# A change to a kernel

A Trainium2 kernel in raw Bass. Each change is traced through the code before it is run; then its result is given, and at the end why.

## The inputs

From the reference program:

~~~python
kernel_name = 'mk_decoder_postln_d1_seqx_r4_e5bc86'
~~~

The reference program's inputs, by name, type and shape:

~~~text
x: float32 [4, 512, 512]
ctx_1024: float32 [4, 512, 256]
L0_attn_wq: float32 [512, 2048]
L0_attn_wk: float32 [512, 2048]
L0_attn_wv: float32 [512, 2048]
L0_attn_conv_q_w: float32 [2048, 4]
L0_attn_conv_k_w: float32 [2048, 4]
L0_attn_conv_v_w: float32 [2048, 4]
L0_attn_A_log: float32 [16]
L0_attn_dt_bias: float32 [2048]
L0_attn_proxy_w: float32 [128, 128]
L0_attn_unc_w: float32 [512, 64]
L0_attn_head_embed: float32 [16, 4]
L0_attn_mlp_w1: float32 [8, 32]
L0_attn_mlp_b1: float32 [32]
L0_attn_mlp_w2: float32 [32, 32]
L0_attn_mlp_b2: float32 [32]
L0_attn_bb_w: float32 [32]
L0_attn_bb_b: float32 [1]
L0_attn_bd_w: float32 [32]
L0_attn_bd_b: float32 [1]
L0_attn_lam_w: float32 [32]
L0_attn_lam_b: float32 [1]
L0_attn_ab_w: float32 [32]
L0_attn_ab_b: float32 [1]
L0_attn_ad_w: float32 [32]
L0_attn_ad_b: float32 [1]
L0_attn_g1_w: float32 [512, 128]
L0_attn_g2_w: float32 [128, 2048]
L0_attn_g2_b: float32 [2048]
L0_attn_onorm_w: float32 [128]
L0_attn_wo: float32 [2048, 512]
L0_xattn_in_proj_w: float32 [512, 256]
L0_xattn_conv_w: float32 [512, 4]
L0_xattn_conv_b: float32 [512]
L0_xattn_x_proj_w: float32 [48, 512]
L0_xattn_dt_proj_w: float32 [512, 16]
L0_xattn_dt_proj_b: float32 [512]
L0_xattn_A_log: float32 [512, 16]
L0_xattn_D: float32 [512]
L0_ffn_Wg: float32 [1408, 512]
L0_ffn_Wu: float32 [1408, 512]
L0_ffn_Wd: float32 [512, 1408]
L0_ffn_Wr: float32 [8, 512]
L0_ffn_Ag: float32 [8, 16, 512]
L0_ffn_Bg: float32 [8, 1408, 16]
L0_ffn_Au: float32 [8, 16, 512]
L0_ffn_Bu: float32 [8, 1408, 16]
L0_ffn_Ad: float32 [8, 16, 1408]
L0_ffn_Bd: float32 [8, 512, 16]
~~~

## The kernel

This version passes the check below. Parts that the changes do not touch are left out, as marked.

~~~python
import math
from contextlib import ExitStack
import concourse.bass as bass
from concourse import mybir
F32 = mybir.dt.float32
I32 = mybir.dt.int32
ALU = mybir.AluOpType
ACT = mybir.ActivationFunctionType
AX_X = mybir.AxisListType.X
P = 128
B, T, D = 4, 512, 512
DC = D // P
TT = T // P
# ... lines 14 to 18 left out
LEVELS = 7
DI, DS, DR, CTX = 512, 16, 16, 256
ET = DI // P
DFF, E, R = 1408, 8, 16
# ... lines 23 to 26 left out
def spread(ap, shape):
    return ap.broadcast_to(shape)
# ... lines 29 to 31 left out
PAIRS = 2 * TT
# ... lines 33 to 35 left out
BW = 32
# ... lines 37 to 50 left out
    at, n = PAIRS * sum(P >> k for k in range(1, level)), TT * (P >> level)
# ... lines 52 to 75 left out
def attn_stage(nc, io):
    with ExitStack() as ctx:
        def sb(name, shape, dt=F32):
            return ctx.enter_context(nc.sbuf_tensor("a_" + name, shape, dt))
        spent = io.setdefault("spent", [])
        def sem(name):
            spent.append(ctx.enter_context(nc.semaphore("a_" + name)))
            return spent[-1]
        pb = ctx.enter_context(nc.psum_tensor("a_pb", [P, 8, 512], F32))
        sum_w = sb("sum_w", [P, P + SUMS])
        ident = sum_w[:, 0:P]
# ... lines 87 to 132 left out
        rows = sb("rows", [P, 6, T])
# ... lines 134 to 162 left out
        cols = o_out[:, 1, 0:12 * B * TT].rearrange("p (q i) -> p q i", q=12)
# ... lines 164 to 201 left out
        taps_ready, tapped, convolved, silued = sem("taps_ready"), sem("tapped"), sem("convolved"), sem("silued")
# ... lines 203 to 231 left out
        const_in, zeroed, soft, bias_sum, bias_kept = (
            sem("const_in"), sem("zeroed"), sem("soft"), sem("bias_sum"), sem("bias_kept"))
        logits, shifted, exped, summed, logged, ent_ready = (
            sem("logits"), sem("shifted"), sem("exped"), sem("summed"), sem("logged"), sem("ent_ready"))
# ... lines 236 to 253 left out
        with nc.Block() as block:
# ... lines 255 to 330 left out
            def _(pe):
# ... lines 332 to 349 left out
                def products(s, level):
# ... lines 351 to 369 left out
                    for i in range(PAIRS):
                        rate, c = divmod(i, TT)
                        if level < FINE:
                            for g in range(BLOCKS):
                                at = slice(c * P + g * BW, c * P + (g + 1) * BW)
# ... lines 375 to 515 left out
                def gram_kq(s):
                    pe.wait_ge(silued, s.due(2, 3, P_Q + 1))
                    pe.wait_ge(vh_squared, s.due(2, 1, 1))
                    for t in range(TT):
                        for g in range(BLOCKS):
                            at = slice(t * P + g * BW, t * P + (g + 1) * BW)
# ... lines 522 to 757 left out
            def _(act):
                def tap(s, ahead, i):
# ... lines 760 to 762 left out
                    nc.scalar.activation(acc[:, i], pb[:, V_BANK if i == P_V else KQ_BANK], ACT.Copy,
                                         scale=taps[:, i, 3:4]).then_inc(tapped, 1)
# ... lines 765 to 799 left out
                def scale_r0(s):
# ... lines 801 to 803 left out
                    for rate in (SLOW, FAST):
                        last = nc.scalar.activation(r_sb[:, rate], v_tok[:, s.ring(-1, 4), 0], ACT.Copy,
                                                    scale=beta_v[:, s.ring(-1, 4), rate, 0:1])
# ... lines 807 to 825 left out
                def scale_o(s):
                    act.wait_ge(rroot_ready, s.due(-3, 1, 1))
                    need(act, o_turned, s.due(-3, 1, 0))
                    for t in range(TT):
                        last = nc.scalar.activation(o_even[:, t], o_tok[:, s.ring(-3, 4), t], ACT.Copy,
                                                    scale=o_squares[:, 2, t:t + 1])
# ... lines 832 to 858 left out
                def tanh_gate(s):
# ... lines 860 to 863 left out
                    nc.scalar.activation(gate[:], pb[:, KQ_BANK], ACT.Tanh, scale=0.5,
                                         bias=g2_half[:]).then_inc(gate_ready, 1)
# ... lines 866 to 920 left out
                def exp_tot(s):
# ... lines 922 to 925 left out
                    nc.scalar.activation(tot[:, s.ring(1, 2)], amp_sums[:], ACT.Exp,
                                         scale=decay[:]).then_inc(tot_ready, 1)
# ... lines 928 to 937 left out
                def ssm_first(step):
                    v_bank = pb[:, V_BANK]
                    if step < ET:
                        act.wait_ge(first_projected, step + 1)
                        nc.scalar.activation(first_tap[:, step], v_bank, ACT.Copy,
                                             scale=first_cols[:, step, 3:4]).then_inc(first_tapped, 1)
                    elif step == FIRST_U:
                        for et in range(ET):
                            act.wait_ge(first_convolved, et + 1)
                            nc.scalar.activation(first_u[:, et], first_tap[:, et], ACT.Silu,
                                                 bias=first_cols[:, et, 4:5]).then_inc(first_u_ready, 1)
# ... lines 949 to 957 left out
                    else:
                        et = step - FIRST_DT
                        act.wait_ge(first_dt_sum, et + 1)
                        bias = first_cols[:, et, 5:6]
# ... lines 962 to 967 left out
                def log_sum(count):
                    tiles = (HEAD_TILES, REST_TILES)[count - 1]
                    act.wait_ge(summed, count)
                    nc.scalar.activation(cols[:, 2, tiles], cols[:, 1, tiles], ACT.Ln).then_inc(logged, 1)
                def keep_bias():
                    act.wait_ge(bias_sum, 1)
                    act.wait_ge(zeroed, 1)
                    nc.scalar.activation(head_cols[:, 0:H, C_BIAS1], hop[:, 0:H], ACT.Identity,
                                         bias=small[:, 4:5]).then_inc(bias_kept, 1)
                    act.wait_ge(bias_kept, 1)
                def keep_g(b):
                    act.wait_ge(g1_sum, b + 1)
                    nc.scalar.copy(g_t[:, b * T:(b + 1) * T], pb[:, (RU, KT_S)[b % 2]]).then_inc(g1_kept, 1)
# ... lines 981 to 1119 left out
                nc.scalar.activation(cols[:, 10], cols[:, 10], ACT.Ln, bias=1.0).then_inc(soft, 1)
# ... lines 1121 to 1123 left out
            def _(dve):
# ... lines 1125 to 1127 left out
                def convolve(s, ahead, i, d):
                    if d == 1:
                        dve.wait_ge(tapped, s.due(ahead, 3, i + 1))
# ... lines 1131 to 1135 left out
                    last.then_inc(convolved if d == 3 else tap_added, 1)
                    if d == 3 and s.batch(ahead) == B - 1:
                        dve.wait_ge(convolved, s.due(ahead, 3, i + 1))
# ... lines 1139 to 1310 left out
                def sum_widths(count):
                    tiles = (HEAD_TILES, REST_TILES)[count - 1]
                    dve.wait_ge(exped, count)
                    nc.vector.tensor_reduce(cols[:, 1, tiles], lgs[:, 1, tiles], AX_X, ALU.add).then_inc(summed, 1)
# ... lines 1315 to 1321 left out
                def entropy(count):
# ... lines 1323 to 1326 left out
                    nc.vector.tensor_scalar(ent[:, tiles], cols[:, 3, tiles], LN_BINS_INV, None, ALU.mult).then_inc(ent_ready, 1)
# ... lines 1328 to 1463 left out
                dve.wait_ge(soft, 1)
# ... lines 1465 to 1469 left out
            def _(pool):
# ... lines 1471 to 1570 left out
                def slot(s):
                    late = s.at(-1)
# ... lines 1573 to 1593 left out
def norm_deviation(act, stats, eps_col, var_ready, dev_ready, due):
    act.wait_ge(var_ready, due)
    act.activation(stats[:, :, 6:7], stats[:, :, 7:8], ACT.Sqrt, bias=eps_col[:]).then_inc(dev_ready, 1)
# ... lines 1597 to 1609 left out
        last = dve.tensor_scalar(out[:, i], sums[:, i], stats[:, i, 8:9], stats[:, i, 6:7],
                                 ALU.subtract, ALU.mult)
    return last
def ssm_block_stage(nc, io):
    with ExitStack() as ctx:
        def sb(name, shape):
            return ctx.enter_context(nc.sbuf_tensor("m_" + name, shape, F32))
        def ps(name, shape):
# ... lines 1618 to 1624 stand in the diff
        onorm = sb("onorm", [P, 2])
        ctx_t = io["soon"][:, 0:4 * T].rearrange("p (q k t) -> p q k t", q=2, k=2)
        w_in = io["soon"][:, 4 * T:].rearrange("p (k d) -> p k d", k=2)
        x2_t_0 = io["soon"][:, 0:4 * T].rearrange("p (k t) -> p k t", k=DC)
        a_gu = io["soon"][:, 4 * T:].rearrange("p (s k r) -> p s k r", s=2, k=DC)
        w_x = sb("w_x", [P, ET, DR + 2 * DS])
        w_dt = sb("w_dt", [DR, DI])
        cols = sb("cols", [P, ET, 4 + 1 + 1 + 1 + DS])
        neg_a = sb("neg_a", [P, ET, DS])
        tap = sb("tap", [P, ET, T])
        u = io["shared"][:, 0:2].rearrange("p b (e t) -> p b e t", e=ET)
        x_dbl = sb("x_dbl", [DR + 2 * DS, T])
# ... lines 1637 to 1641 left out
        rank_rows = io["shared"][:, 2, 2 * T:4 * T].rearrange("p (s t) -> p s t", s=2)
        probs = io["shared"][:, 0, 0:11 * TT * E].rearrange("p (q t e) -> p q t e", q=11, t=TT)
        compare = io["shared"][:, 0, T:T + 2 * TT * E * E].rearrange("p (q t e) -> p q t e", q=2, t=TT)
        b_rows = sb("b_rows", [P, ROWS, T])
# ... lines 1646 to 1651 stand in the diff
        w_gu = io["big"][:, 0:2 * DC * DFF].rearrange("p (s k c) -> p s k c", s=2, k=DC)
        sums = sb("sums", [P, TT, D])
        x1 = sb("x1", [P, TT, D])
        gated = sb("gated", [P, TT, D])
# ... lines 1656 to 1665 stand in the diff
        o_weights = sem("o_weights")
        w_o_ready = sem("w_o_ready")
# ... lines 1668 to 1674 left out
        tapped = sem("tapped")
        convolved = sem("convolved")
        u_ready = sem("u_ready")
        dbl_sum = sem("dbl_sum")
        dbl_ready = sem("dbl_ready")
        dbl_stored = sem("dbl_stored")
        dt_sum = sem("dt_sum")
        soft_kept = sem("soft_kept")
# ... lines 1683 to 1685 left out
        b_in = [sem(f"b_in{i}") for i in range(ROWS)]
        c_in = [sem(f"c_in{i}") for i in range(ROWS)]
        da_ready = sem("da_ready")
        dbu_ready = sem("dbu_ready")
# ... lines 1690 to 1695 stand in the diff
        var_ready = sem("var_ready")
        dev_ready = sem("dev_ready")
# ... lines 1698 to 1715 left out
        share_ready = sem("share_ready")
        rank_sum = sem("rank_sum")
# ... lines 1718 to 1726 stand in the diff
        O_START, O_SHORT = 12, 10
        NORM_1, NORM_2 = 52, 18
        FINISH, GATE, TURN_G, TURN_X = 6, 7, 8, 30
        def o_tokens(b, tt):
            at = b * T + tt * P
# ... lines 1732 to 1743 stand in the diff
                    sp.dma_start(c_rows[:, q], spread(io["ssm_bc"][0, DS + q:DS + q + 1], [P, T])).then_inc(c_in[q], 16)
                sp.dma_start(ident[:], io["ident"]).then_inc(weights, 16)
                sp.dma_start(w_in[:], io["ssm_in_w"]).then_inc(weights, 16)
                sp.dma_start(ctx_t[:, 1], io["ctx_t"][1]).then_inc(ctx_in[1], 16)
                sp.dma_start(w_x[:], io["ssm_x_w"]).then_inc(weights, 16)
                sp.dma_start(w_dt[:], io["ssm_dt_w"]).then_inc(weights, 16)
# ... lines 1750 to 1755 left out
                sp.dma_start(ctx_t[:, 0], io["ctx_t"][2]).then_inc(ctx_in[0], 16)
                for ended in io.get("spent", []):
                    sp.sem_clear(ended)
                def load_o(q):
                    b, tt = divmod(q, TT)
                    sp.wait_ge(o_sum, q - 1)
                    sp.dma_start(o_t[:, q % 2], o_tokens(b, tt)).then_inc(o_in[q % 2], 16)
                for b in range(B):
                    if b:
                        sp.wait_ge(dbl_stored, 16 * b)
# ... lines 1766 to 1773 stand in the diff
                            sp.dma_start(sums[:], io["x_rows"][b]).then_inc(x_in, 16)
                        if n in (3, 6, 9, 12) and (b or n > 3) and b * TT + n // 3 < B * TT:
                            load_o(b * TT + n // 3)
                        if n == DS // 2 and b == 1:
                            sp.wait_ge(projected, ET)
                            sp.dma_start(ctx_t[:, 1], io["ctx_t"][3]).then_inc(ctx_in[1], 16)
                        if n == 5 and b == B - 1:
                            sp.wait_ge(projected, (B - 1) * ET)
                            sp.wait_ge(x2_t_stored, 16)
                            sp.dma_start(x2_t_0, io["x2_t"][0]).then_inc(soon_in, 16)
                            sp.dma_start(a_gu, io["a_gu"]).then_inc(soon_in, 16)
# ... lines 1785 to 1791 left out
                for at in range(0, FC * P, 3 * P):
                    cols_of = slice(at, min(at + 3 * P, FC * P))
                    loaded = io["base_weights"] if at == 0 else io["more_weights"]
# ... lines 1795 to 1802 left out
            def _(pe):
                pe.wait_ge(weights, 16 * 6)
                def prepare(b, step):
                    done = (b - 1) * ET
                    if step < ET:
                        et = step
                        if et == 0:
# ... lines 1810 to 1836 stand in the diff
                        if q == 0:
                            pe.wait_ge(w_o_ready, 4)
                        pe.wait_ge(o_in[q % 2], 16 * (q // 2 + 1))
                        if q:
                            pe.wait_ge(o_added, q)
                    mm = nc.tensor.matmul(p_o[:], o_t[:, q % 2, head], w_o[:, head], start=(head == 0), stop=(head == H - 1),
                                          skip_group_check=True)
                    if head == H - 1:
                        mm.then_inc(o_sum, 1)
                def turn_gated(b, lt):
# ... lines 1847 to 1852 left out
                    for et in range(ET):
                        mm = nc.tensor.transpose(p_turn[:, et * P:(et + 1) * P], gated[:, et, lt * P:(lt + 1) * P], ident[:])
                    mm.then_inc(g_turned, 1)
                def turn_x2(b, k):
# ... lines 1857 to 1860 left out
                    for lt in range(TT):
                        mm = nc.tensor.transpose(p_turn[:, lt * P:(lt + 1) * P], x1[:, lt, k * P:(k + 1) * P], ident[:])
                    mm.then_inc(x2_turned, 1)
                def score():
                    pe.wait_ge(soon_in, 32)
# ... lines 1866 to 1879 stand in the diff
                    pe.wait_ge(wide_ready, 1)
                    pe.wait_ge(y_ready, B * ET)
                    for q in range(4):
                        for tt in range(TT):
                            mm = nc.tensor.transpose(p_y[:, q, tt * P:(tt + 1) * P], wide[:, q, tt], ident[:])
                    mm.then_inc(turned, 1)
                def sum_state(j):
                    b, i = divmod(j, N)
                    n, et = divmod(i, ET)
                    if n == 0 and b:
                        pe.wait_ge(y_ready, (b - 1) * ET + et + 1)
# ... lines 1891 to 1901 stand in the diff
                                project(b, tt, head)
                        if b and i - TURN_G in (0, 2, 4, 6):
# ... lines 1904 to 1906 left out
                        step = ahead(b, i, PE_STEPS)
# ... lines 1908 to 1910 left out
                            score()
                        if b == B - 1 and i == RANK_U:
# ... lines 1913 to 1920 stand in the diff
                for k in range(DC):
                    turn_x2(B - 1, k)
            @block.scalar
            def _(act):
                act.wait_ge(cols_in, 16)
                nc.scalar.activation(neg_a[:], cols[:, :, 7:], ACT.Exp)
                act.drain()
                nc.scalar.activation(neg_a[:], neg_a[:], ACT.Copy, scale=-1.0).then_inc(neg_a_ready, 1)
                act.wait_ge(neg_a_ready, 1)
                def prepare(b, step):
                    done = (b - 1) * ET
                    if step < ET:
                        et = step
# ... lines 1934 to 1940 stand in the diff
                            if b >= 2 and et == 0:
                                act.wait_ge(y_ready, (b - 1) * ET)
                            nc.scalar.activation(u[:, b % 2, et], tap[:, et], ACT.Silu, bias=cols[:, et, 4:5]).then_inc(u_ready, 1)
                    elif step == DBL:
# ... lines 1945 to 1969 stand in the diff
                                         bias=eps_col[:]).then_inc(dev_ready, 1)
                def scaled(q, dst, func, src):
                    for i in range(TT):
                        last = nc.scalar.activation(dst[:, i], src[:, i], func, scale=stats[:, q % 2, i, DEV:DEV + 1],
                                                    bias=stats[:, q % 2, i, SHIFT:SHIFT + 1])
# ... lines 1975 to 1988 left out
                def keep_x2_t(b, k):
                    act.wait_ge(x2_turned, b * DC + k + 1)
                    if b and k == 0:
                        act.wait_ge(x2_t_stored, 16 * b)
# ... lines 1993 to 1999 stand in the diff
                def keep_share(slot):
                    act.wait_ge(turned, 1)
                    nc.scalar.copy(share[:, slot], p_y[:, 2 + slot]).then_inc(share_ready, 1)
                def decay(j):
                    b, i = divmod(j, N)
                    n, et = divmod(i, ET)
                    row = b * DS + n
                    if i == 0:
                        act.wait_ge(delta_ready, b + 1)
                    if row >= 2 and et == 0:
                        act.wait_ge(scanned, row - 1)
                    nc.scalar.activation(da[:, row % 2, et, 1:T], delta[:, b % 2, et, 1:T], ACT.Exp,
                                         scale=neg_a[:, et, n:n + 1]).then_inc(da_ready, 1)
                def scale_w_o(part):
                    if part == 0:
                        act.wait_ge(onorm_in, 16)
                        nc.scalar.activation(onorm[:, 1:2], onorm[:, 0:1], ACT.Copy, scale=0.5).then_inc(half_ready, 1)
                        act.wait_ge(half_ready, 1)
                        act.wait_ge(o_weights, 16)
                    heads = slice(part * H // 4, (part + 1) * H // 4)
# ... lines 2020 to 2029 stand in the diff
                        if step is not None:
                            prepare(b + 1, step)
# ... lines 2032 to 2038 left out
                            deviation(2 * b - 1)
                        if b and i == NORM_2 + 7:
# ... lines 2041 to 2046 stand in the diff
                deviation(2 * B - 1)
                norm_2(B - 1)
# ... lines 2049 to 2053 left out
            def _(dve):
# ... lines 2055 to 2057 left out
                def prepare(b, step):
                    done = (b - 1) * ET
                    if step < ET:
                        et = step
# ... lines 2062 to 2068 stand in the diff
                        last.then_inc(convolved, 1)
                    elif step == DU:
                        if b:
                            dve.wait_ge(soft_ready, b)
                            dve.wait_ge(u_ready, done + ET)
                        linear = du[:, b % 2] if b else delta[:, 1]
                        nc.vector.tensor_tensor(delta[:, b % 2], delta[:, b % 2], linear, ALU.add).then_inc(delta_ready, 1)
                        dve.wait_ge(delta_ready, b + 1)
                        nc.vector.tensor_tensor(du[:, b % 2], delta[:, b % 2], u[:, b % 2], ALU.mult).then_inc(du_ready, 1)
                def times_b(row):
                    b, n = divmod(row, DS)
                    dve.wait_ge(b_in[row % ROWS], 16 * (row // ROWS + 1))
                    if n == 0:
                        dve.wait_ge(du_ready, b + 1)
                    if row >= 3:
                        dve.wait_ge(summed, (row - 2) * ET)
                    nc.vector.tensor_tensor(h[:, row % 3], du[:, b % 2], spread(b_rows[:, row % ROWS:row % ROWS + 1], [P, ET, T]),
                                            ALU.mult).then_inc(dbu_ready, 1)
                def scan(row):
                    dve.wait_ge(da_ready, (row + 1) * ET)
                    dve.wait_ge(dbu_ready, row + 1)
                    steps = h[:, row % 3].rearrange("p e t -> p (e t)")
                    nc.vector.tensor_tensor_scan(steps, da[:, row % 2].rearrange("p e t -> p (e t)"), steps,
                                                 0.0, ALU.mult, ALU.add).then_inc(scanned, 1)
# ... lines 2093 to 2103 stand in the diff
                def add_o(b, tt):
                    if tt == 0:
                        dve.wait_ge(x_in, 16 * (b + 1))
                    dve.wait_ge(o_sum, b * TT + tt + 1)
                    nc.vector.tensor_tensor(sums[:, tt], sums[:, tt], p_o[:], ALU.add).then_inc(o_added, 1)
# ... lines 2109 to 2123 left out
                def gate(b):
                    dve.wait_ge(z_ready, b + 1)
                    dve.wait_ge(y_ready, b * ET + ET)
                    nc.vector.tensor_tensor(gated[:], y_out[:], gated[:], ALU.mult).then_inc(gated_ready, 1)
                def add_gated(b, lt):
                    dve.wait_ge(x1_ready, b + 1)
                    dve.wait_ge(g_turned, b * TT + lt + 1)
# ... lines 2131 to 2137 stand in the diff
                                            ALU.subtract).then_inc(shifted, 1)
                def share_of_sum():
                    dve.wait_ge(exped, 1)
# ... lines 2141 to 2144 left out
                    nc.vector.tensor_tensor(probs[:, 5], probs[:, 1], spread(probs[:, 4, :, 0:1], [P, TT, E]), ALU.mult)
                def compare_shares():
                    dve.drain()
                    other = spread(probs[:, 5].unsqueeze(2), [P, TT, E, E])
                    own = spread(probs[:, 5].unsqueeze(3), [P, TT, E, E])
                    more = compare[:, 0].rearrange("p t (a c) -> p t a c", a=E)
                    same = compare[:, 1].rearrange("p t (a c) -> p t a c", a=E)
# ... lines 2152 to 2154 left out
                    nc.vector.tensor_tensor(compare[:, 1], compare[:, 1],
                                            spread(before[:].rearrange("p a c -> p (a c)").unsqueeze(1), [P, TT, E * E]),
                                            ALU.mult)
                def rank_shares():
                    dve.drain()
                    more = compare[:, 0].rearrange("p t (a c) -> p t a c", a=E)
                    same = compare[:, 1].rearrange("p t (a c) -> p t a c", a=E)
# ... lines 2162 to 2168 left out
                def widen_masks():
# ... lines 2170 to 2174 left out
                    for q in range(4):
                        last = nc.vector.tensor_copy(wide[:, q].rearrange("p t (e r) -> p t e r", r=R),
                                                     spread(probs[:, 7 + q].unsqueeze(3), [P, TT, E, R]))
                    last.then_inc(wide_ready, 1)
                def choose():
                    dve.wait_ge(turned, 1)
                    dve.wait_ge(rank_ready, 2)
                    for slot in range(2):
                        for side in range(2):
                            last = nc.vector.tensor_tensor(chosen[:, side, slot], rank_rows[:, side],
                                                           p_y[:, slot], ALU.mult)
                    last.then_inc(chosen_ready, 1)
                prepare(0, DU)
                dve.wait_ge(cols_in, 16)
                times_b(0)
                for b in range(B):
                    for i in range(N):
                        n, et = divmod(i, ET)
                        row = b * DS + n
                        if et == 0:
                            scan(row)
# ... lines 2196 to 2204 left out
                        tt, at = o_step(b, i)
# ... lines 2206 to 2230 left out
def mlp_stage(nc, io):
    with ExitStack() as ctx:
        def sb(name, shape, dt=F32):
            return ctx.enter_context(nc.sbuf_tensor("f_" + name, shape, dt))
        def sem(name):
            return ctx.enter_context(nc.semaphore("f_" + name))
        pb = ctx.enter_context(nc.psum_tensor("f_pb", [P, 8, 512], F32))
        ident, w_r, before = io["ident_sb"], io["w_r_sb"], io["before_sb"]
        eps_col = sb("eps_col", [P, 1])
        w_gu = io["big"][:, 0:2 * DC * DFF].rearrange("p (s k c) -> p s k c", s=2, k=DC)
        a_gu = io["soon"][:, 4 * T:].rearrange("p (s k r) -> p s k r", s=2, k=DC)
# ... lines 2242 to 2246 left out
        rank_rows = sb("rank_rows", [P, 2, T])
# ... lines 2248 to 2267 left out
        items = []
# ... lines 2269 to 2295 left out
        rank_ready = sem("rank_ready")
# ... lines 2297 to 2307 left out
        with nc.Block() as block:
# ... lines 2309 to 2330 left out
            def _(pe):
                def score_parts(b):
                    pe.wait_ge(x2_t_in, 16 * b)
                    pe.wait_ge(h_ready, b * NI)
                    for k in range(DC):
                        at = slice(k * P // DC, (k + 1) * P // DC)
# ... lines 2337 to 2352 left out
                def turn(b):
                    pe.wait_ge(wide_ready, b)
                    pe.wait_ge(rank_ready, 2 * b)
# ... lines 2356 to 2359 left out
                for b in range(B):
                    def down_project(m):
# ... lines 2362 to 2364 left out
                        nc.tensor.matmul(pb[:, DOWN + slot], a_d[:, c], h_lora[:, (b * NL + m) % RING],
                                         start=(c == 0), stop=(c == FC - 1), skip_group_check=True).then_inc(down_sum, 1)
                    m = 0
                    for n, (slot, c, j) in enumerate(items):
# ... lines 2369 to 2384 left out
                        cols = slice(c * P, (c + 1) * P)
# ... lines 2386 to 2420 left out
            def _(act):
                def choose(b):
                    act.wait_ge(shifted, b)
                    nc.scalar.activation(probs[:, 1], probs[:, 0], ACT.Exp).then_inc(exped, 1)
                    for side in range(2):
                        act.wait_ge(rank_sum, 2 * (b - 1) + side + 1)
                        nc.scalar.copy(rank_rows[:, side], pb[:, RANKS + side]).then_inc(rank_ready, 1)
                def keep_parts(b):
                    act.wait_ge(part_sum, b)
                    nc.scalar.copy(parts[:], pb[:, SCORES]).then_inc(part_kept, 1)
                def keep_share(b):
                    act.wait_ge(turned, b)
                    for slot in range(2):
                        nc.scalar.copy(share[:, slot], pb[:, MASK_BANKS[2 + slot]]).then_inc(share_ready, 1)
# ... lines 2435 to 2447 left out
            def _(dve):
# ... lines 2449 to 2489 left out
                def choose(b):
                    dve.wait_ge(turned, b)
                    dve.wait_ge(rank_ready, 2 * b)
# ... lines 2493 to 2498 left out
                for b in range(B):
# ... lines 2500 to 2523 left out
                    for tt in range(TT):
                        dve.wait_ge(out_sum, b * TT + tt + 1)
                        nc.vector.tensor_tensor(outs[:, tt], x2[:, tt], pb[:, tt], ALU.add).then_inc(added, 1)
# ... lines 2527 to 2529 left out
def layouts(inputs, np):
# ... lines 2531 to 2533 left out
    def rows(x, n):
        return pack(x.reshape(n, P, -1).transpose(1, 0, 2))
    def blocks_of(x):
        return pack(np.kron(np.eye(TT, dtype=np.float32), x))
    ident = np.eye(P, dtype=np.float32)
# ... lines 2539 to 2589 left out
    def b_rows(x):
# ... lines 2591 to 2595 left out
    out["before"] = pack(np.tile(np.tril(np.ones((E, E), np.float32), -1)[None], (P, 1, 1)))
    return out
def kernel(**inputs):
# ... lines 2599 to 2603 left out
    io = {n: nc.dram_tensor("in_" + n, a.shape, mybir.dt.from_np(a.dtype), kind="ExternalInput").ap()
          for n, a in arrays.items()}
# ... lines 2606 to 2608 left out
        io[name] = nc.dram_tensor(name, shape, F32, kind="Internal").ap()
    io["out"] = nc.dram_tensor("out_0_dram", (B, P, TT, D), F32, kind="ExternalOutput").ap()
    with nc.sbuf_tensor("a_x_t", [P, DC, B * T], F32) as shared:
# ... lines 2612 to 2623 left out
~~~

## The check

Each version is built for the chip and then run in the instruction-level simulator with its race detector on. The run must end, and the outputs must be finite and agree with the reference within bounds. A version can fail by a data race, a semaphore race, a deadlock, NaN or inf, wrong values, a read of memory that it has not written, or a refusal by the build. The simulator fills memory that was never written with NaN and refuses most reads of bytes that still belong to an earlier tile. The race detector takes semaphore waits and drains, with what follows from them, as order. Queue order serves between TensorE's matmuls and transposes, except in the row-tile case below; on another engine it does not order a compute instruction's write after an earlier compute instruction's read, whatever the distance. It also counts as data races, when nothing orders them, two engines on one PSUM bank and 32-partition quadrant, reads included; two matmuls from different row tiles of one tiling mode into one bank and quadrant; and two Pool instructions in which different Q7 cores both read or both write the same 16 partitions, the cores being counted from each operand's start partition. A wait on an engine's compute instruction covers its earlier compute instructions. Most reads of SBUF or PSUM bytes last written under another tensor's name are refused, padding included.

## Change 1, to the kernel above

~~~diff
--- before.py
+++ after.py
@@ -1618,7 +1618,9 @@
             return ctx.enter_context(nc.psum_tensor("m_" + name, list(shape), F32))
         def sem(name):
             return ctx.enter_context(nc.semaphore("m_" + name))
-        ROWS, LEAD = 3, 4
+        ROWS, LEAD = 2, 4
+        SIDE = 2
+        TURNED = ET - SIDE
         N = ET * DS
         ident, w_r, before = io["ident_sb"], io["w_r_sb"], io["before_sb"]
         eps_col = sb("eps_col", [P, 1])
@@ -1646,6 +1648,8 @@
         c_rows = sb("c_rows", [P, ROWS, T])
         da = sb("da", [P, 2, ET, T])
         h = sb("h", [P, 3, ET, T])
+        h_turned_c = sb("h_turned_c", [P, TURNED, T])
+        c_token = sb("c_token", [P, 2, TT, DS])
         y_out = tap
         w_o = io["big"][:, 0:H * D].rearrange("p (h d) -> p h d", h=H)
         o_t = io["big"][:, H * D:].rearrange("p (q h t) -> p q h t", q=2, h=H)
@@ -1656,10 +1660,11 @@
         x2_t = sb("x2_t", [P, DC, T])
         stats = sb("stats", [P, 2, TT, 12])
         p_y = ps("p_y", (P, ET, T))
-        p_x = ps("p_x", (P, 2, T))
+        p_x = ps("p_x", (P, T))
+        p_h = ps("p_h", (P, T))
         p_o = ps("p_o", (P, D))
         p_turn = ps("p_turn", (P, D))
-        p_d = p_x[0:DR + 2 * DS, 0]
+        p_d = p_x[0:DR + 2 * DS]
         MEAN, VAR, DEV, SHIFT = 8, 9, 10, 11
         weights = sem("weights")
         cols_in = sem("cols_in")
@@ -1690,6 +1695,13 @@
         scanned = sem("scanned")
         cs_ready = sem("cs_ready")
         summed = sem("summed")
+        c_rows_in = sem("c_rows_in")
+        c_turned = sem("c_turned")
+        c_token_ready = sem("c_token_ready")
+        h_turned = sem("h_turned")
+        h_scaled = sem("h_scaled")
+        y_kept = sem("y_kept")
+        y_turned = sem("y_turned")
         y_ready = sem("y_ready")
         o_sum = sem("o_sum")
         o_added = sem("o_added")
@@ -1718,9 +1730,10 @@
         rank_ready = sem("rank_ready")
         for name in ("base_weights", "more_weights"):
             io[name] = io["held"].enter_context(nc.semaphore("k_" + name))
-        U, DBL, DT, SOFT_EXP, SOFT_LOG, DU = range(ET, ET + 6)
-        PE_STEPS = {4 + 6 * et: et for et in range(ET)} | {31: DBL, 36: DT}
-        ACT_STEPS = {8 + 6 * et: et for et in range(ET)} | {30: U, 35: DBL, 40: DT, 43: SOFT_EXP, 46: SOFT_LOG}
+        U, DBL, SOFT_EXP, SOFT_LOG, DU, C_TOKEN, DT = range(ET, ET + 7)
+        PE_STEPS = {4 + 6 * et: et for et in range(ET)} | {31: DBL} | {36 + 2 * et: DT + et for et in range(ET)} | {47: C_TOKEN}
+        ACT_STEPS = ({8 + 6 * et: et for et in range(ET)} | {30: U, 35: DBL, 44: SOFT_EXP, 46: SOFT_LOG, 47: C_TOKEN}
+                     | {37 + 2 * et: DT + et for et in range(ET)})
         DVE_STEPS = {8 + 6 * et: et for et in range(ET)} | {49: DU}
         SCORE, RANK_U, SHIFT_S, RANK_G = 50, 54, 58, 60
         O_SPAN, O_STEPS = 13, 9
@@ -1732,12 +1745,20 @@
             return io["attn_o"][:, :, at:at + P].rearrange("h p t -> p h t")
         def o_step(b, i):
             return divmod(i - O_START, O_SHORT) if b == 0 else divmod(i, O_SPAN)
+        def flips_before_c(b):
+            at = [i for i, step in PE_STEPS.items() if step == C_TOKEN][0]
+            rows = (b - 1) * DS + at // ET - 1
+            return rows * TURNED + min(at % ET, TURNED)
+        def tokens_before(row):
+            at = [i for i, step in PE_STEPS.items() if step == C_TOKEN][0]
+            return min(1 + (row + 1) // DS + (1 if (row + 1) % DS > at // ET else 0), B)
         def ahead(b, i, steps):
             return steps.get(i) if b + 1 < B else None
         with nc.Block() as block:
             @block.sync
             def _(sp):
                 sp.dma_start(cols[:], io["ssm_cols"]).then_inc(cols_in, 16)
+                sp.dma_start(x_dbl[DR + DS:], io["ssm_bc"][0, DS:]).then_inc(c_rows_in, 16)
                 sp.dma_start(onorm[:, 0:1], io["onorm"]).then_inc(onorm_in, 16)
                 for q in range(ROWS):
                     sp.dma_start(b_rows[:, q], spread(io["ssm_bc"][0, q:q + 1], [P, T])).then_inc(b_in[q], 16)
@@ -1766,8 +1787,10 @@
                     for n in range(0 if b else ROWS, DS):
                         k = b * DS + n
                         if k >= ROWS:
+                            sp.wait_ge(dbu_ready, k - ROWS + 1)
+                        sp.dma_start(b_rows[:, k % ROWS], spread(io["ssm_bc"][b, n:n + 1], [P, T])).then_inc(b_in[k % ROWS], 16)
+                        if k >= ROWS:
                             sp.wait_ge(cs_ready, k - ROWS + 1)
-                        sp.dma_start(b_rows[:, k % ROWS], spread(io["ssm_bc"][b, n:n + 1], [P, T])).then_inc(b_in[k % ROWS], 16)
                         sp.dma_start(c_rows[:, k % ROWS], spread(io["ssm_bc"][b, DS + n:DS + n + 1], [P, T])).then_inc(c_in[k % ROWS], 16)
                         if n == 1 and b:
                             sp.wait_ge(z_ready, b)
@@ -1810,27 +1833,60 @@
                             pe.wait_ge(ctx_in[b % 2], 16 * ((b + 1) // 2))
                             if b > 1:
                                 pe.wait_ge(soft_kept, done)
-                        if et >= 2:
-                            pe.wait_ge(convolved, done + et - 1)
+                        else:
+                            pe.wait_ge(convolved, done + et)
                         for k in range(2):
-                            mm = nc.tensor.matmul(p_x[:, et % 2], w_in[:, k, et * P:(et + 1) * P], ctx_t[:, b % 2, k],
+                            mm = nc.tensor.matmul(p_x[:], w_in[:, k, et * P:(et + 1) * P], ctx_t[:, b % 2, k],
                                                   start=(k == 0), stop=(k == 1))
                         mm.then_inc(projected, 1)
                     elif step == DBL:
-                        pe.wait_ge(convolved, done + ET - 1)
+                        pe.wait_ge(convolved, done + ET)
                         for et in range(ET):
                             pe.wait_ge(u_ready, done + et + 1)
                             mm = nc.tensor.matmul(p_d, w_x[:, et], u[:, b % 2, et],
                                                   start=(et == 0), stop=(et == ET - 1))
                         mm.then_inc(dbl_sum, 1)
+                    elif step == C_TOKEN:
+                        turn_c(b)
                     else:
+                        et = step - DT
                         pe.wait_ge(dbl_ready, b)
-                        pe.wait_ge(convolved, done + ET)
-                        for et in range(ET):
-                            if et >= 2:
-                                pe.wait_ge(soft_kept, done + et - 1)
-                            nc.tensor.matmul(p_x[:, et % 2], w_dt[:, et * P:(et + 1) * P], x_dbl[0:DR, :],
-                                             start=True, stop=True).then_inc(dt_sum, 1)
+                        if et:
+                            pe.wait_ge(soft_kept, done + et)
+                        nc.tensor.matmul(p_x[:], w_dt[:, et * P:(et + 1) * P], x_dbl[0:DR, :],
+                                         start=True, stop=True).then_inc(dt_sum, 1)
+                def turn_c(b):
+                    if b:
+                        pe.wait_ge(dbl_ready, b)
+                        pe.wait_ge(h_scaled, flips_before_c(b))
+                    else:
+                        pe.wait_ge(c_rows_in, 16)
+                    for tt in range(TT):
+                        mm = nc.tensor.transpose(p_h[:, tt * DS:(tt + 1) * DS], x_dbl[DR + DS:, tt * P:(tt + 1) * P],
+                                                 ident[DR + DS:DR + 2 * DS, DR + DS:DR + 2 * DS])
+                    mm.then_inc(c_turned, 1)
+                def turn_h(row, et):
+                    q = row * TURNED + et - SIDE
+                    pe.wait_ge(scanned, row + 1)
+                    if q:
+                        pe.wait_ge(h_scaled, q)
+                    pe.wait_ge(c_token_ready, tokens_before(row))
+                    for tt in range(TT):
+                        mm = nc.tensor.transpose(p_h[:, tt * P:(tt + 1) * P], h[:, row % 3, et, tt * P:(tt + 1) * P], ident[:])
+                    mm.then_inc(h_turned, 1)
+                def sum_turned(row, et):
+                    b, n = divmod(row, DS)
+                    if n == 0 and b:
+                        pe.wait_ge(y_ready, (b - 1) * ET + et + 1)
+                    pe.wait_ge(h_scaled, row * TURNED + et - SIDE + 1)
+                    nc.tensor.matmul(p_y[:, et], ident[:], h_turned_c[:, et - SIDE],
+                                     start=(n == 0), stop=(n == DS - 1), skip_group_check=True).then_inc(summed, 1)
+                def turn_y(b, et):
+                    pe.wait_ge(y_kept, b * TURNED + et - SIDE + 1)
+                    for tt in range(TT):
+                        mm = nc.tensor.transpose(p_y[:, et, tt * P:(tt + 1) * P], h_turned_c[:, et - SIDE, tt * P:(tt + 1) * P],
+                                                 ident[:])
+                    mm.then_inc(y_turned, 1)
                 def project(b, tt, head):
                     q = b * TT + tt
                     if head == 0:
@@ -1866,14 +1922,16 @@
                     pe.wait_ge(soft_kept, (B - 1) * ET)
                     for tt in range(TT):
                         for k in range(DC):
-                            mm = nc.tensor.matmul(p_x[:, 0, tt * E:(tt + 1) * E], x2_t_0[:, k, tt * P:(tt + 1) * P],
+                            mm = nc.tensor.matmul(p_x[:, tt * E:(tt + 1) * E], x2_t_0[:, k, tt * P:(tt + 1) * P],
                                                   w_r[:, k, 0:E], start=(k == 0), stop=(k == DC - 1))
                     mm.then_inc(scores, 1)
                 def rank(side):
                     if side == 0:
                         pe.wait_ge(shifted, 1)
+                    else:
+                        pe.wait_ge(o_added, B * TT)
                     for k in range(DC):
-                        mm = nc.tensor.matmul(p_x[:, side], a_gu[:, side, k], x2_t_0[:, k],
+                        mm = nc.tensor.matmul((p_x, p_o)[side][:], a_gu[:, side, k], x2_t_0[:, k],
                                               start=(k == 0), stop=(k == DC - 1))
                     mm.then_inc(rank_sum, 1)
                 def turn_masks():
@@ -1891,11 +1949,21 @@
                     pe.wait_ge(cs_ready, b * DS + n + 1)
                     nc.tensor.matmul(p_y[:, et], ident[:], h[:, (b * DS + n) % 3, et],
                                      start=(n == 0), stop=(n == DS - 1), skip_group_check=True).then_inc(summed, 1)
+                turn_c(0)
                 for b in range(B):
                     for i in range(N):
-                        if i % ET == 1 and b * N + i > ET:
-                            for et in range(ET):
-                                sum_state(b * N + i - 1 - ET + et)
+                        if b and i == ET:
+                            for et in range(SIDE, ET):
+                                turn_y(b - 1, et)
+                        before_row = b * DS + i // ET - 1
+                        if before_row >= 0:
+                            if i % ET < TURNED:
+                                turn_h(before_row, SIDE + i % ET)
+                            if i % ET == 1:
+                                for et in range(SIDE):
+                                    sum_state(before_row * ET + et)
+                            if i % ET >= ET - TURNED:
+                                sum_turned(before_row, i % ET)
                         tt, at = o_step(b, i)
                         if 0 <= tt < TT and at < O_STEPS:
                             for head in range(at * H // O_STEPS, (at + 1) * H // O_STEPS):
@@ -1913,8 +1981,14 @@
                             rank(1)
                         if b == B - 1 and i == RANK_G:
                             rank(0)
-                for j in range(B * N - ET, B * N):
-                    sum_state(j)
+                for et in range(SIDE):
+                    sum_state(B * N - ET + et)
+                for et in range(SIDE, ET):
+                    turn_h(B * DS - 1, et)
+                for et in range(SIDE, ET):
+                    sum_turned(B * DS - 1, et)
+                for et in range(SIDE, ET):
+                    turn_y(B - 1, et)
                 for lt in range(TT):
                     turn_gated(B - 1, lt)
                 turn_masks()
@@ -1934,7 +2008,7 @@
                         act.wait_ge(projected, done + et + 1)
                         if b >= 2:
                             act.wait_ge(gated_ready, b - 1)
-                        nc.scalar.activation(tap[:, et], p_x[:, et % 2], ACT.Copy, scale=cols[:, et, 3:4]).then_inc(tapped, 1)
+                        nc.scalar.activation(tap[:, et], p_x[:], ACT.Copy, scale=cols[:, et, 3:4]).then_inc(tapped, 1)
                     elif step == U:
                         for et in range(ET):
                             act.wait_ge(convolved, done + et + 1)
@@ -1945,25 +2019,46 @@
                         act.wait_ge(dbl_sum, b)
                         if b > 1:
                             act.wait_ge(dbl_stored, 16 * (b - 1))
+                        act.wait_ge(c_turned, b)
                         nc.scalar.copy(x_dbl[:], p_d).then_inc(dbl_ready, 1)
                         act.wait_ge(dbl_ready, b)
                         act.dma_start(io["ssm_bc"][b], x_dbl[DR:, :]).then_inc(dbl_stored, 16)
-                    elif step == DT:
+                    elif step >= DT:
                         soft, linear = delta[:, b % 2], du[:, b % 2]
-                        for et in range(ET):
-                            act.wait_ge(dt_sum, done + et + 1)
-                            bias = cols[:, et, 5:6]
-                            if b >= 2 and et == 0:
-                                act.wait_ge(dbu_ready, (b - 1) * DS)
-                                act.wait_ge(da_ready, (b - 1) * N)
-                            nc.scalar.activation(soft[:, et], p_x[:, et % 2], ACT.Abs, bias=bias)
-                            nc.scalar.activation(linear[:, et], p_x[:, et % 2], ACT.Relu, bias=bias).then_inc(soft_kept, 1)
+                        et = step - DT
+                        act.wait_ge(dt_sum, done + et + 1)
+                        bias = cols[:, et, 5:6]
+                        if b >= 2 and et == 0:
+                            act.wait_ge(dbu_ready, (b - 1) * DS)
+                            act.wait_ge(da_ready, (b - 1) * N)
+                        nc.scalar.activation(soft[:, et], p_x[:], ACT.Abs, bias=bias)
+                        nc.scalar.activation(linear[:, et], p_x[:], ACT.Relu, bias=bias).then_inc(soft_kept, 1)
+                    elif step == C_TOKEN:
+                        keep_c(b)
                     elif step == SOFT_EXP:
                         act.drain()
                         nc.scalar.activation(delta[:, b % 2], delta[:, b % 2], ACT.Exp, scale=-1.0)
                     else:
                         act.drain()
                         nc.scalar.activation(delta[:, b % 2], delta[:, b % 2], ACT.Ln, bias=1.0).then_inc(soft_ready, 1)
+                def keep_c(b):
+                    act.wait_ge(c_turned, b + 1)
+                    nc.scalar.copy(c_token[:, b % 2].rearrange("p t n -> p (t n)"), p_h[:, 0:TT * DS]).then_inc(c_token_ready, 1)
+                def scale_h(row, et):
+                    b, n = divmod(row, DS)
+                    act.wait_ge(h_turned, row * TURNED + et - SIDE + 1)
+                    act.wait_ge(c_token_ready, b + 1)
+                    if n == 0 and b:
+                        act.wait_ge(y_turned, (b - 1) * TURNED + et - SIDE + 1)
+                    elif row:
+                        act.wait_ge(summed, (row - 1) * ET + et + 1)
+                    for tt in range(TT):
+                        last = nc.scalar.activation(h_turned_c[:, et - SIDE, tt * P:(tt + 1) * P], p_h[:, tt * P:(tt + 1) * P],
+                                                    ACT.Copy, scale=c_token[:, b % 2, tt, n:n + 1])
+                    last.then_inc(h_scaled, 1)
+                def keep_y(b, et):
+                    act.wait_ge(summed, b * N + N - ET + et + 1)
+                    nc.scalar.copy(h_turned_c[:, et - SIDE], p_y[:, et]).then_inc(y_kept, 1)
                 def deviation(q):
                     act.wait_ge(var_ready, q + 1)
                     nc.scalar.activation(stats[:, q % 2, :, DEV:DEV + 1], stats[:, q % 2, :, VAR:VAR + 1], ACT.Sqrt,
@@ -1993,7 +2088,7 @@
                     nc.scalar.copy(x2_t[:, k], p_turn[:]).then_inc(x2_t_ready, 1)
                 def keep_rank(side):
                     act.wait_ge(rank_sum, 2 - side)
-                    nc.scalar.copy(rank_rows[:, side], p_x[:, side]).then_inc(rank_ready, 1)
+                    nc.scalar.copy(rank_rows[:, side], (p_x, p_o)[side][:]).then_inc(rank_ready, 1)
                 def exp_shifted():
                     act.wait_ge(shifted, 1)
                     nc.scalar.activation(probs[:, 1], probs[:, 0], ACT.Exp).then_inc(exped, 1)
@@ -2020,10 +2115,17 @@
                     nc.scalar.activation(w_o[:, heads], w_o[:, heads], ACT.Copy, scale=onorm[:, 1:2]).then_inc(w_o_ready, 1)
                 for j in range(LEAD):
                     decay(j)
+                keep_c(0)
                 for b in range(B):
                     for i in range(N):
                         if b * N + i + LEAD < B * N:
                             decay(b * N + i + LEAD)
+                        before_row = b * DS + i // ET - 1
+                        if before_row >= 0 and i % ET < TURNED:
+                            scale_h(before_row, SIDE + i % ET)
+                        if b and i == ET - 1:
+                            for et in range(SIDE, ET):
+                                keep_y(b - 1, et)
                         if b == 0 and 4 <= i < 12 and i % 2 == 0:
                             scale_w_o((i - 4) // 2)
                         step = ahead(b, i, ACT_STEPS)
@@ -2041,6 +2143,10 @@
                             norm_2(b - 1)
                         if b and i - TURN_X - 3 in (0, 3, 6, 9):
                             keep_x2_t(b - 1, (i - TURN_X - 3) // 3)
+                for et in range(SIDE, ET):
+                    scale_h(B * DS - 1, et)
+                for et in range(SIDE, ET):
+                    keep_y(B - 1, et)
                 keep_rank(1)
                 exp_shifted()
                 keep_rank(0)
@@ -2062,7 +2168,7 @@
                         dve.wait_ge(tapped, done + et + 1)
                         for s in range(1, 4):
                             last = nc.vector.scalar_tensor_tensor(
-                                tap[:, et, s:T], p_x[:, et % 2, 0:T - s], cols[:, et, 3 - s:4 - s],
+                                tap[:, et, s:T], p_x[:, 0:T - s], cols[:, et, 3 - s:4 - s],
                                 tap[:, et, s:T], ALU.mult, ALU.add)
                             if s < 3:
                                 dve.drain()
@@ -2093,11 +2199,15 @@
                 def times_c(row):
                     dve.wait_ge(c_in[row % ROWS], 16 * (row // ROWS + 1))
                     dve.wait_ge(scanned, row + 1)
-                    nc.vector.tensor_tensor(h[:, row % 3], h[:, row % 3], spread(c_rows[:, row % ROWS:row % ROWS + 1], [P, ET, T]),
+                    nc.vector.tensor_tensor(h[:, row % 3, 0:SIDE], h[:, row % 3, 0:SIDE],
+                                            spread(c_rows[:, row % ROWS:row % ROWS + 1], [P, SIDE, T]),
                                             ALU.mult).then_inc(cs_ready, 1)
                 def finish(b):
                     for et in range(ET):
-                        dve.wait_ge(summed, b * N + N - ET + et + 1)
+                        if et < SIDE:
+                            dve.wait_ge(summed, b * N + N - ET + et + 1)
+                        else:
+                            dve.wait_ge(y_turned, b * TURNED + et - SIDE + 1)
                         nc.vector.scalar_tensor_tensor(
                             y_out[:, et], u[:, b % 2, et], cols[:, et, 6:7], p_y[:, et],
                             ALU.mult, ALU.add).then_inc(y_ready, 1)
@@ -2131,7 +2241,7 @@
                     nc.vector.tensor_tensor(x1[:, lt], x1[:, lt], p_turn[:], ALU.add).then_inc(g_added, 1)
                 def shift_scores():
                     dve.wait_ge(scores, 1)
-                    s = p_x[:, 0, 0:TT * E].rearrange("p (t e) -> p t e", e=E)
+                    s = p_x[:, 0:TT * E].rearrange("p (t e) -> p t e", e=E)
                     nc.vector.tensor_reduce(probs[:, 2, :, 0], s, AX_X, ALU.max)
                     dve.drain()
                     nc.vector.tensor_tensor(probs[:, 0], s, spread(probs[:, 2, :, 0:1], [P, TT, E]),
~~~

### Trace

**1. Hunks in order.**
- ROWS 3→2; SIDE=2, TURNED=2. New SBUF tensors are h_turned_c [P,2,512] and c_token [P,2,4,16].
- PSUM: p_x shrinks to one bank and p_h is new. p_y (4) + p_x + p_h + p_o + p_turn = 8 banks.
- Seven semaphores are added and two b_in/c_in are dropped.
- Steps: DT is split in four, and C_TOKEN falls at 47.
- SP: loads x_dbl[32:48] at the start; the b_rows wait becomes dbu_ready.
- PE: turn_c, turn_h, sum_turned, turn_y; DT per et; rank(1) goes to p_o.
- ACT: keep_c, scale_h, keep_y; DBL waits c_turned.
- DVE: times_c covers only et 0,1; finish waits y_turned for et 2,3.

**2. Space.** h_turned_c adds 4096 bytes per partition and c_token 512. b_rows and c_rows each lose 2048, so growth is 512 bytes. The SBUF total cannot be formed from the printed lines. PSUM is exactly 8 banks. Net semaphore growth is five; the overall count is not printed.

**3. Step numbers.** `range(ET, ET + 7)` gives U=4, DBL=5, SOFT_EXP=6, SOFT_LOG=7, DU=8, C_TOKEN=9, DT=10, with DT+et running 10..13. ACT keys 8,14,20,26,30,35,37,39,41,43,44,46,47 do not clash, nor do PE keys 4,10,16,22,31,36,38,40,42,47. ACT's `step >= DT` excludes 9, and PE tests C_TOKEN before its else.

**4. Initial C.** SP writes x_dbl partitions 32–47 and PE waits `c_rows_in, 16` before turn_c(0). ident is covered by `weights, 16 * 6`. Each transpose has K=16 at partition 32, an identity slice [32:48,32:48], and output [128,16]. Both operands start at 32, a legal row position. All four use the same row tile. The other 16-row matmul, w_dt, starts at row 0 but writes p_x, another bank, so no row-tile pair meets in one bank.

**5. Is x_dbl overwritten too early?** ACT's DBL copy for b waits `c_turned, b`, meaning turn_c(0..b-1) are complete. It also waits dbl_sum and dbl_stored, and ACT itself waited dt_sum for the old rank rows. For b=1 the SP load is ordered through c_rows_in → c_turned.

**6. p_h between turn_h and turn_c.** For batch b+1 at PE i=47, flips_before_c gives rows=16b+10 and count (16b+10)·2+2. PE has issued turn_h for rows up to 16b+10, both ets (i=44, 45). The number therefore equals every flip so far; with b=0 it is 22. ACT delivers the last at i=45, before its keep_c at 47. The next turn_h is row 16b+11: tokens_before = 1+b+1 = b+2, the count after keep_c(b+1). Row 16b+10 gives b+1, row 16b+15 gives b+2, and the last batch is capped at 4. Row 0 gives 1, met by keep_c(0). The bank is exclusive at every handover.

**7. c_token reuse on ACT.** keep_c(2) overwrites slot 0, read by scale_h in batch 0; queue order alone would not count. keep_c(2) waits c_turned 3, which PE raises after waiting h_scaled 54, covering all 32 of batch 0's flips. Reads after the write carry `c_token_ready, b + 1`.

**8. Flip pipeline.**
- Row 0: PE i=4 turn_h(0,2) waits scanned 1. ACT i=4 scale_h raises h_scaled to 1. PE i=5 turn_h(0,3) waits 1, then does sum_state for et 0,1. At i=6, 7 sum_turned waits 1 and 2.
- summed thus rises in order et 0,1,2,3, so `(row - 1) * ET + et + 1` in scale_h names the exact earlier reader of h_turned_c.
- Row 20: q=40, 41, and summed 79, 80 for the previous row.
- Row 63 runs in the tails: PE sum_state, turn_h with 126 and 127, sum_turned, turn_y; ACT scale_h twice, then keep_y.

**9. Does DVE refill h under PE?** times_b(row+3) waits summed (row+1)·ET. PE's matmuls complete in order, as the Trainium skill's TensorE page states, so sum_turned(row,3) covers turn_h(row). times_c touches only `0:SIDE`, disjoint from the halves being transposed.

**10. Batch boundary; a circular wait?**
- At batch b, PE i=2, 3 finishes row 16b-1. ACT i=3 issues decay, then keep_y, waiting those sums. PE i=4 turn_y waits y_kept.
- PE i=5 sum_state waits y_ready, from DVE finish at 6, which needs y_turned from PE i=4. Before that DVE needs times_b(16b+1): summed 64b-4, met before PE i=2. da for row 16b+1 is issued by ACT i=3 before keep_y.
- scale_h(16b) waits y_turned, raised at PE i=4 ahead of its turn_h. No cycle appears.
- keep_y overwrites h_turned_c after summed proves PE read it. DVE reads p_y banks 2,3 only after y_turned, and the next sum waits y_ready.

**11. Layout.** p_h holds [time, channel] per 128-block. The scale is c_token[time, tt, n] = C[n, tt·128+time]. Accumulating over n and turning back restores [channel, time], and et 0,1 keep the old product.

**12. p_x in one bank.** Projection et≥1 waits `convolved, done + et`; et 0 waits soft_kept for b>1. DBL waits `done + ET`. DT et 0 waits dbl_ready, later ones `soft_kept, done + et`. PE 36/38/40/42 alternate with ACT 37/39/41/43; SOFT_EXP at 44 drains first. score waits soft_kept 12, and rank(0) waits shifted.

**13. rank(1) on p_o.** It waits o_added 16. The last projection is at i=47 (3·13+8), and rank(1) is issued at 54. The DVE line placing add_o is left out; o_sum does not depend on the rank. keep_rank(1) reads p_o after rank_sum 1.

**14. SP with two slots.** b_rows k waits dbu_ready k-1, i.e. times_b(k-2); c_rows waits cs_ready k-1, i.e. times_c(k-2). Each earlier reader also waited on the same slot's semaphore, so no two loads share a count. times_b(r+1) needs SP past c load r, hence times_c(r-2), whichever way DVE orders times_b(r+1) and times_c(r). load_o at b=0, n=6 waits o_sum 1 (PE i=20, row 5), while DVE already has row 6. This runs on.

**15. Tail order.** exp_shifted now follows keep_y(3), which needs times_c(63) and scan(63). DVE's call of share_of_sum is in left-out lines; only a call before times_c(63) would block.

**16. Weighing.** No fault is found in the printed lines. The riskiest new access is the shared bank p_h at turn_c, closed by `pe.wait_ge(h_scaled, flips_before_c(b))` together with `pe.wait_ge(c_token_ready, tokens_before(row))`. Remaining doubt lies in unseen space, semaphore totals and the tail order. The forecast is a pass.

Verdict before the run: it passes the check (chance of passing: 80 in 100).

### Result

The version passed the check. It also gave the right result on a Trainium2 chip.

## Why change 1 passed

A near version deadlocked:

~~~text
DeadlockException: Deadlock detected!
simulate(): machine quiescent with 22 timeline(s) still parked — deadlock:
  Core 0: PE waits for ACT, ACT waits for PE.
  Core 0: PE is stuck at I-74121 (Matmult, kernel.py:1875): m_c_token_ready (Sem248) is 1 and must be >= 2. ACT I-76131 (TensorCopy, kernel.py:2046) would add 1, but comes 5 instructions after I-76125, where ACT is stuck; 2 more instructions would add to it.
  Core 0: ACT is stuck at I-76125 (EventSemaphore, just before kernel.py:2056): m_h_turned (Sem249) is 22 and must be >= 23. PE I-74124 (Matmult, kernel.py:1875) would add 1, but comes 3 instructions after I-74121, where PE is stuck; 105 more instructions would add to it.
  C
~~~

From that version to this one:

~~~diff
--- before.py
+++ after.py
@@ -1733,5 +1733,5 @@
         U, DBL, SOFT_EXP, SOFT_LOG, DU, C_TOKEN, DT = range(ET, ET + 7)
         PE_STEPS = {4 + 6 * et: et for et in range(ET)} | {31: DBL} | {36 + 2 * et: DT + et for et in range(ET)} | {47: C_TOKEN}
-        ACT_STEPS = ({8 + 6 * et: et for et in range(ET)} | {30: U, 35: DBL, 44: SOFT_EXP, 46: SOFT_LOG, 48: C_TOKEN}
+        ACT_STEPS = ({8 + 6 * et: et for et in range(ET)} | {30: U, 35: DBL, 44: SOFT_EXP, 46: SOFT_LOG, 47: C_TOKEN}
                      | {37 + 2 * et: DT + et for et in range(ET)})
         DVE_STEPS = {8 + 6 * et: et for et in range(ET)} | {49: DU}
~~~

The easiest place to break is the hand-over of the single bank `p_h` from state flips to the C transpose and back. PE does `turn_c(1)` at trip 47, after `h_scaled` 22. Its next flip, of row 11 at trip 48, first waits `c_token_ready` for `tokens_before(11)`: 47 // 4 = 11 and 12 > 11, so 2.

On ACT each trip runs `scale_h` ahead of `prepare`. Trip 47 has 47 % 4 = 3, so no `scale_h`, and `47: C_TOKEN` puts `keep_c(1)` in front of trip 48's `scale_h(11, 2)`. That call waits `h_turned` 11·2 + 1 = 23.

The near version differs only in `48: C_TOKEN`. There `scale_h(11, 2)` precedes `keep_c(1)` in one trip. The message shows the cycle: PE I-74121 holds at `m_c_token_ready` 1 of 2. The copy that would add 1, I-76131, comes 5 instructions behind ACT's I-76125, stuck at `m_h_turned` 22 of 23. PE's I-74124, which would raise it, is 3 behind I-74121.

The rule, from code and message: an engine stopped at a wait never reaches its later increment, so `keep_c` must be issued before the scaling of any flip that waits for it.

The trace in hindsight. The forecast was right. Step 6 decided it: it recounts 22 flips, `tokens_before` of 2 for row 11, and "before its keep_c at 47". It treats the place as one of exclusive use of the bank. It leaves unsaid that ACT's next `scale_h`, at trip 48, waits on the flip that `keep_c` releases; step 10 looks for a cycle only at the batch boundary. So the numbers are there and the deadlock risk is closed only by implication.



Steps 13 and 15 rested on left-out DVE lines, and step 10 on the unseen place of `finish` in DVE's loop. The pass settles those, along with the doubts over space, semaphore totals and tail order.

To carry over. When two engines share one bank for two jobs and each walks its own step table, check that the releasing copy is issued, in program order, before the first instruction on its engine that waits for what it releases. Test the trip on each side of the table entry.
